# Reordered setup loads and table stores, tensor-engine warm-up matmuls, and a separate buffer for the late residual rows of a graph-attention kernel

A Trainium2 kernel in raw Bass, reviewed for correctness before it was run.

## The reference

~~~python
import numpy as np
import jax
import jax.numpy as jnp
def _softmax(x, axis=-1):
    return jax.nn.softmax(x, axis=axis)
def _gelu(x):
    return jax.nn.gelu(x, approximate=True)
def _silu(x):
    return jax.nn.silu(x)
def _sigmoid(x):
    return jax.nn.sigmoid(x)
def _layernorm(x, axis=-1, eps=1e-05):
    m = jnp.mean(x, axis=axis, keepdims=True)
    v = jnp.var(x, axis=axis, keepdims=True)
    return (x - m) / jnp.sqrt(v + eps)
def _scatter_add(tgt, idx, src, axis=0):
    return tgt.at[idx].add(src)
def _segment_sum(src, seg, n):
    return jax.ops.segment_sum(src, seg, n)
kernel_name = 'mk_gnn_resnorm_d1_gnn_r16_466f2a'
def setup_inputs(seed: int=0):
    np.random.seed(seed)
    _w = jnp.asarray
    def _rec_inputs():
        import jax
        import jax.numpy as jnp
        _gk = jax.random.key(seed)
        x = -0.000202 + 1 * jax.random.normal(jax.random.fold_in(_gk, 1), (3125, 128), jnp.float32)
        src = jax.random.randint(jax.random.fold_in(_gk, 2), (100000,), 0, 3125, jnp.int32)
        dst = jax.random.randint(jax.random.fold_in(_gk, 3), (100000,), 0, 3125, jnp.int32)
        _o = jnp.argsort(dst, stable=True)
        src = src[_o]
        dst = dst[_o]
        edge_type_5 = jax.random.randint(jax.random.fold_in(_gk, 12), (100000,), 0, 5, jnp.int32)
        return (x, src, dst, edge_type_5)
    x, src, dst, edge_type_5 = _rec_inputs()
    def _L0_gnn_setup():
        import jax, jax.numpy as jnp
        import numpy as np
        N = 3125
        E = 40000
        HIDDEN = 128
        R = 5
        HEADS = 8
        HEAD_DIM = HIDDEN // HEADS
        LN_EPS = 1e-05
        def _fused_forward(node_embeddings, W_Q, W_K, W_V, attn_bias, out_proj_w, out_proj_b, ln_gamma, ln_beta, edge_index, edge_types):
            src, dst = (edge_index[0], edge_index[1])
            n = node_embeddings.shape[0]
            x_src = node_embeddings[src]
            x_dst = node_embeddings[dst]
            scale = HEAD_DIM ** 0.5
            NEG = jnp.float32(-1000000000.0)
            out = jnp.zeros((n, HEADS, HEAD_DIM), dtype=node_embeddings.dtype)
            for r in range(R):
                mask = edge_types == r
                q = jnp.einsum('eh,khd->ekd', x_dst, W_Q[r])
                k = jnp.einsum('eh,khd->ekd', x_src, W_K[r])
                v = jnp.einsum('eh,khd->ekd', x_src, W_V[r])
                logits = (q * k).sum(-1) / scale + attn_bias[r][None, :]
                masked_logits = jnp.where(mask[:, None], logits, NEG)
                max_v = jax.ops.segment_max(masked_logits, dst, num_segments=n)
                max_v = jnp.maximum(max_v, NEG)
                exp_l = jnp.where(mask[:, None], jnp.exp(masked_logits - max_v[dst]), 0.0)
                sum_exp = jax.ops.segment_sum(exp_l, dst, num_segments=n)
                attn = exp_l / (sum_exp[dst] + 1e-12)
                out = out + jax.ops.segment_sum(attn[:, :, None] * v, dst, num_segments=n)
            out = out.reshape(n, HIDDEN)
            out = out @ out_proj_w.T + out_proj_b
            h = out + node_embeddings
            mu = h.mean(-1, keepdims=True)
            var = ((h - mu) ** 2).mean(-1, keepdims=True)
            return (h - mu) / jnp.sqrt(var + LN_EPS) * ln_gamma + ln_beta
        key = jax.random.key(seed)
        ks = jax.random.split(key, 10)
        bound = float(np.sqrt(6.0 / (HIDDEN + HEAD_DIM)))
        pbound = float(np.sqrt(1.0 / HIDDEN))
        return {'node_embeddings': jax.random.normal(ks[0], (N, HIDDEN), dtype=jnp.float32), 'edge_index': jax.random.randint(ks[1], (2, E), 0, N, dtype=jnp.int64), 'edge_types': jax.random.randint(ks[2], (E,), 0, R, dtype=jnp.int64), 'W_Q': jax.random.uniform(ks[3], (R, HEADS, HIDDEN, HEAD_DIM), minval=-bound, maxval=bound, dtype=jnp.float32), 'W_K': jax.random.uniform(ks[4], (R, HEADS, HIDDEN, HEAD_DIM), minval=-bound, maxval=bound, dtype=jnp.float32), 'W_V': jax.random.uniform(ks[5], (R, HEADS, HIDDEN, HEAD_DIM), minval=-bound, maxval=bound, dtype=jnp.float32), 'attn_bias': jnp.zeros((R, HEADS), dtype=jnp.float32), 'out_proj_w': jax.random.uniform(ks[6], (HIDDEN, HIDDEN), minval=-pbound, maxval=pbound, dtype=jnp.float32), 'out_proj_b': jax.random.uniform(ks[7], (HIDDEN,), minval=-pbound, maxval=pbound, dtype=jnp.float32), 'ln_gamma': jnp.ones((HIDDEN,), dtype=jnp.float32), 'ln_beta': jnp.zeros((HIDDEN,), dtype=jnp.float32)}
    _L0_gnn_all = _L0_gnn_setup()
    _L0_gnn_in = {k: v for k, v in _L0_gnn_all.items() if k in ('W_Q', 'W_K', 'W_V', 'attn_bias', 'out_proj_w', 'out_proj_b', 'ln_gamma', 'ln_beta')}
    del _L0_gnn_all
    return {'x': x, 'src': src, 'dst': dst, 'edge_type_5': edge_type_5, 'L0_gnn_W_Q': _L0_gnn_in['W_Q'], 'L0_gnn_W_K': _L0_gnn_in['W_K'], 'L0_gnn_W_V': _L0_gnn_in['W_V'], 'L0_gnn_attn_bias': _L0_gnn_in['attn_bias'], 'L0_gnn_out_proj_w': _L0_gnn_in['out_proj_w'], 'L0_gnn_out_proj_b': _L0_gnn_in['out_proj_b'], 'L0_gnn_ln_gamma': _L0_gnn_in['ln_gamma'], 'L0_gnn_ln_beta': _L0_gnn_in['ln_beta']}
def reference(x, src, dst, edge_type_5, L0_gnn_W_Q, L0_gnn_W_K, L0_gnn_W_V, L0_gnn_attn_bias, L0_gnn_out_proj_w, L0_gnn_out_proj_b, L0_gnn_ln_gamma, L0_gnn_ln_beta):
    import jax
    import jax.numpy as jnp
    def _L0_gnn_ref(node_embeddings, edge_index, edge_types, W_Q, W_K, W_V, attn_bias, out_proj_w, out_proj_b, ln_gamma, ln_beta):
        import jax, jax.numpy as jnp
        import numpy as np
        N = 3125
        E = 40000
        HIDDEN = 128
        R = 5
        HEADS = 8
        HEAD_DIM = HIDDEN // HEADS
        LN_EPS = 1e-05
        def _fused_forward(node_embeddings, W_Q, W_K, W_V, attn_bias, out_proj_w, out_proj_b, ln_gamma, ln_beta, edge_index, edge_types):
            src, dst = (edge_index[0], edge_index[1])
            n = node_embeddings.shape[0]
            x_src = node_embeddings[src]
            x_dst = node_embeddings[dst]
            scale = HEAD_DIM ** 0.5
            NEG = jnp.float32(-1000000000.0)
            out = jnp.zeros((n, HEADS, HEAD_DIM), dtype=node_embeddings.dtype)
            for r in range(R):
                mask = edge_types == r
                q = jnp.einsum('eh,khd->ekd', x_dst, W_Q[r])
                k = jnp.einsum('eh,khd->ekd', x_src, W_K[r])
                v = jnp.einsum('eh,khd->ekd', x_src, W_V[r])
                logits = (q * k).sum(-1) / scale + attn_bias[r][None, :]
                masked_logits = jnp.where(mask[:, None], logits, NEG)
                max_v = jax.ops.segment_max(masked_logits, dst, num_segments=n)
                max_v = jnp.maximum(max_v, NEG)
                exp_l = jnp.where(mask[:, None], jnp.exp(masked_logits - max_v[dst]), 0.0)
                sum_exp = jax.ops.segment_sum(exp_l, dst, num_segments=n)
                attn = exp_l / (sum_exp[dst] + 1e-12)
                out = out + jax.ops.segment_sum(attn[:, :, None] * v, dst, num_segments=n)
            out = out.reshape(n, HIDDEN)
            out = out @ out_proj_w.T + out_proj_b
            h = out + node_embeddings
            mu = h.mean(-1, keepdims=True)
            var = ((h - mu) ** 2).mean(-1, keepdims=True)
            return (h - mu) / jnp.sqrt(var + LN_EPS) * ln_gamma + ln_beta
        return _fused_forward(node_embeddings, W_Q, W_K, W_V, attn_bias, out_proj_w, out_proj_b, ln_gamma, ln_beta, edge_index, edge_types)
    edge_index = jnp.stack([src, dst])
    x = _layernorm(x + _L0_gnn_ref(x, edge_index, edge_type_5, L0_gnn_W_Q, L0_gnn_W_K, L0_gnn_W_V, L0_gnn_attn_bias, L0_gnn_out_proj_w, L0_gnn_out_proj_b, L0_gnn_ln_gamma, L0_gnn_ln_beta), axis=-1)
    return x
_drawn_inputs = setup_inputs
def setup_inputs(seed=0):
    import zlib
    import numpy as np
    out = dict(_drawn_inputs(seed))
    spreads = {'L0_gnn_attn_bias': (0.0, 0.8),
     'L0_gnn_ln_gamma': (1.0, 0.2),
     'L0_gnn_ln_beta': (0.0, 0.1)}
    factors = {'L0_gnn_out_proj_b': 2.891}
    for name, (base, spread) in spreads.items():
        noise = np.random.default_rng([zlib.crc32(name.encode()), seed]).standard_normal(out[name].shape)
        drawn = base * np.exp(spread * noise) if base else spread * noise
        out[name] = jnp.asarray(drawn.astype(out[name].dtype))
    for name, factor in factors.items():
        out[name] = (out[name] * factor).astype(out[name].dtype)
    return out
~~~

## The kernel before

This version passed the check below.

Parts that the change does not touch are left out, as marked.

~~~python
import concourse.bass as bass
from concourse import mybir
from contextlib import ExitStack
from dataclasses import dataclass, field
N = 3125
E = 100000
R = 5
H = 8
D = 16
C = 128
NB = 25
NQ = 196
HQ = 100
NQP = 2 * HQ
NT = 4 * NQ
KEYS = N * R
DUP_ROW = KEYS + 128
ROWS = 16128
QW = C + H
AW = C + H
NEG = -1.0e9
FAR = -1.0e30
LOW = -1.0e38
TINY = 2.0 ** -100
EPS = 1e-5
SPAN = 24
SLOTS = 64
KR = 15
OR = 4
AR = 4
MR = 3
PUT_M = range(1, 64)
PF = 3
POOL = 12000
COUNT = 12
STG = 4
G = 3
STREAM = 66
NW = STREAM
LASTW = NW - 1
QW512 = 512
GH = G * R * H
MROW = 641
F32 = mybir.dt.float32
BF16 = mybir.dt.bfloat16
I32 = mybir.dt.int32
U32 = mybir.dt.uint32
ALU = mybir.AluOpType
ACT = mybir.ActivationFunctionType
AX = mybir.AxisListType
# ... lines 51 to 69 left out
FIRST_Q = (0, 8, 16, 17)
def need(b):
    return min(m for m in range(NQ) if low_block(quad_of(m)) <= b <= last_block(quad_of(m)))
LATER_Q = sorted((b for b in range(NB) if b not in FIRST_Q), key=need)
QSTEPS = 7
for _n, _b in enumerate(LATER_Q):
    assert QSTEPS * _n + 6 <= need(_b) - 2, (_n, _b, need(_b))
class Region:
    def __init__(self, ap):
        self.ap = ap
        self.off = 0
# ... lines 81 to 100 left out
END = 193
FRONT = [*range(192), 192, 194, 196, 193, 195, 197]
IN_RING, EARLY_HOT = 183, 192
LATE = 19
LATE_ROOTS = [(4, 1), (4, 2), (5, 1), (6, 1), (5, 2), (6, 2), (7, 1), (8, 1), (7, 2), (9, 1), (8, 2), (9, 2)]
def root_count(g, k):
    return 2 * g + k if g < 4 else 9 + LATE_ROOTS.index((g, k))
VSET = counts([
# ... lines 109 to 126 left out
LIMITS = [steps_of(lambda q: 128 * (last_block(q) + 1) - 26), steps_of(lambda q: 128 * low_block(q))]
PSET = counts([("id0", 1), ("id", 1), ("pid", 1), ("io32", 1), ("io5", 1), ("ones", 1),
               ("lims", len(LIMITS[0]) + len(LIMITS[1]))])
PIECES = ((0, 2), (2, 6), (6, 13), (13, NB))
X_IN = {4: 0, 8: 1, 12: 2, 16: 3, 20: 4}
X_ADD = {s + 6: k for s, k in X_IN.items()}
# ... lines 133 to 144 left out
RING = 2048
# ... lines 146 to 159 left out
FORWARD = counts([(i, len(forward_runs(i))) for i in range(NW)])
BACKWARD = counts([(i, len(backward_runs(i))) for i in range(NW)])
SHIFT = counts([(i, len(shift_runs(i))) for i in range(NW)])
SUM = counts([(i, len(sum_runs(i))) for i in range(NW)])
TOTAL = counts([(i, len(total_runs(i))) for i in range(NW)])
NORM = counts([(i, len(norm_runs(i))) for i in range(NW)])
WEIGH = counts([(i, len(weigh_runs(i))) for i in range(NW)])
# ... lines 167 to 180 left out
SIZES = (5, 5, 5, 4, 1, 1, 1, 1, 1, 1)
LAST_FRONTS = {186: 195, 187: 196, 188: 196, 189: 197, 190: 197, 191: 197,
# ... lines 183 to 219 left out
def build(nc, x_t, x_b, w_kv, w_q, w_o, params, edges, natural, firsts, out):
    ctx = ExitStack()
    with ctx:
        def sb(name, shape, dt=F32):
            return ctx.enter_context(nc.sbuf_tensor(name, shape, dt))
        def ps(name, shape, dt=F32):
            return ctx.enter_context(nc.psum_tensor(name, shape, dt))
        def sem(name):
            return ctx.enter_context(nc.semaphore(name))
        def sems(name, n):
            return [sem(f"{name}{k}") for k in range(n)]
        KV = nc.dram_tensor("KVtab", [NB * 640, 2 * C], F32).ap()
        QT = nc.dram_tensor("Qtab", [NB * 640, QW], F32).ap()
        QF = nc.dram_tensor("Qfast", [NB * 640, 3 * C], BF16).ap()
        MX = nc.dram_tensor("MXtab", [ROWS, H], F32).ap()
        ACC = nc.dram_tensor("ACCtab", [ROWS, AW], F32).ap()
        RK = nc.dram_tensor("Ktab", [NQP, 512], BF16).ap()
        MT = nc.dram_tensor("Mtab", [NQP, 2 * MROW], BF16).ap()
# ... lines 238 to 263 left out
        LT = ps("LT", [128, 1536])
# ... lines 265 to 268 left out
        W = early.take([2, R, C])
# ... lines 270 to 309 left out
        L = room.take([NT * H])
# ... lines 311 to 318 left out
        GX = room.take([H, 128])
        gmx = room.take([H])
        ex = room.take([H])
        EV = room.take([AW])
# ... lines 323 to 326 left out
        stq = room.take([2, R, QW])
        assert room.off <= (KR + 2) * 8 * C - NT
        room = Region(pool[:, :])
        res = room.take([NB, C])
        fh = room.take([2, C])
        fst = room.take([2, 6])
        fmv = room.take([2, 2])
        fsd = room.take([2])
        feps = room.take([1])
        assert room.off <= NB * 128 + 2 * R * C
        kv = ring[:, :].rearrange("p (s j c) -> p s j c", s=KR + 2, j=4)
        room = Region(pool[:, :])
        ohr = room.take([OR, 4 * C], BF16)
        ab = room.take([4 * C], BF16)
        prod = room.take([4 * C])
        stc = room.take([R, 3, C], BF16)
        Fb = room.take([RING], parts=GH)
        Xb = room.take([RING], parts=GH)
        Sb = room.take([RING], parts=GH)
        Wb = room.take([RING], parts=GH)
        assert room.off <= POOL
        Mt = sb("Mt", [GH, 640])
        Et = sb("Et", [GH, 640])
        Tt = sb("Tt", [GH, 704])
        Yt = sb("Yt", [GH, 704])
        mk = sb("mk", [GH, MR, MROW, 2], BF16)
        carry = sb("carry", [GH, 64])
        av = sb("av", [128, AR, 4 * C])
        rkb = sb("rkb", [128, 3, 512], BF16)
        qwin = sb("qwin", [128, 2, 3 * C], BF16)
        xqT = sb("xqT", [128, 2, C])
        ohn = sb("ohn", [128, AR, 4, 32])
        ohl = sb("ohl", [128, NQ + 2 - EARLY_HOT, 4, 32])
        LW = sb("LW", [128, 3, 4, G, H])
        LX = sb("LX", [128, 4, G, H])
        LM = sb("LM", [128, 2, 4 * G, R, H])
        npid = sb("npid", [128, 1])
        one = sb("one", [128, 1])
        epst = sb("epst", [128, 1])
        tiny = sb("tiny", [128, 1])
        st = sb("st", [128, 2, 6])
        mv = sb("mv", [128, 2, 10, 2])
        sd = sb("sd", [128, 2, 10])
        vset, counted, pset = sem("vset"), sem("counted"), sem("pset")
        nat_in, typ_in, first_in, edges_in = sem("nat_in"), sem("typ_in"), sem("first_in"), sem("edges_in")
        xT_in, xb_in, clamp_in = sems("xT_in", len(PIECES)), sems("xb_in", len(X_IN)), sem("clamp_in")
        kvw_in, qw_in, small_in = sem("kvw_in"), sem("qw_in"), sem("small_in")
        k_lift, v_lift, r4_lift = sem("k_lift"), sem("v_lift"), sem("r4_lift")
        k_packed, v_packed, r4_packed = sem("k_packed"), sem("v_packed"), sem("r4_packed")
        q_lift, q4_lift = sem("q_lift"), sem("q4_lift")
        kv_stored, qf_stored = sems("kv_stored", STG), sems("qf_stored", len(FIRST_Q))
        rk_stored, mt_stored = sem("rk_stored"), sem("mt_stored")
        tick = sem("tick")
        g_fill, g_tri, tab_filled = sem("g_fill"), sem("g_tri"), sem("tab_filled")
        q_packed, q4_packed, qt_stored = sem("q_packed"), sem("q4_packed"), sem("qt_stored")
        qg_lift, qg4_lift = sem("qg_lift"), sem("qg4_lift")
        ga_vec, ga_mm, ga_in, mx_put = sem("ga_vec"), sem("ga_mm"), sem("ga_in"), sem("mx_put")
        gb_vec, gb_mm, gb_in, gb_exp, acc_put = sem("gb_vec"), sem("gb_mm"), sem("gb_in"), sem("gb_exp"), sem("acc_put")
        gc_in, gc_vec, gc_turn = sem("gc_in"), sem("gc_vec"), sem("gc_turn")
        gf_mm, gf_vec, gf_root, gf_out = sem("gf_mm"), sem("gf_vec"), sem("gf_root"), sem("gf_out")
        x_ready = sem("x_ready")
        kv_in = sems("kv_in", 6)
# ... lines 389 to 411 left out
        def fronts_until(s):
            return sum(len(v) for k, v in plan.fronts.items() if k <= s)
        def parts(ap):
            return ap.rearrange("p (r c) -> p r c", c=C)
        def lift(e, b, to, w, r0, r1):
# ... lines 417 to 465 left out
                k = plan.done[step_of[o]].index(o)
                return pp[0][:, 128 * (k + 1):128 * (k + 2)]
            return {19: pp[7][:, 0:128], 20: pp[5][:, 0:128], 21: pp[5][:, 128:256],
                    22: pp[7][:, 128:256], 23: pp[7][:, 256:384], 24: pp[5][:, 256:384]}[o]
        def hot_at(f):
            return ohn[:, f % AR, :, :] if f < EARLY_HOT else ohl[:, f - EARLY_HOT, :, :]
        def mark_nodes(e, f):
            q = quad_of(FRONT[f])
            return e.tensor_tensor(hot_at(f), reln[:, 4 * q:4 * q + 4, None].broadcast_to([128, 4, 32]),
                                   io32[:, None, :].broadcast_to([128, 4, 32]), ALU.is_equal)
        def weighed_at(f):
            if f >= IN_RING:
                return kv[:, home(FRONT[f]), :, 0:C]
            return av[:, f % AR, :].rearrange("p (j c) -> p j c", j=4)
        def sync_setup(e):
            e.dma_start(W.rearrange("p k r c -> p (k r c)"), w_kv).then_inc(kvw_in, 16)
            e.dma_start(natd.rearrange("p c e -> p (c e)"), natural[:, 0:2 * (MROW + 1)]).then_inc(nat_in, 16)
            e.dma_start(natp.rearrange("p k c e -> p (k c e)"), natural[:, 2 * (MROW + 1):]).then_inc(typ_in, 16)
            e.dma_start(first[:, :], firsts.partition_broadcast(128)).then_inc(first_in, 16)
            for g in range(G):
                e.dma_start(clamp[g * R * H:(g + 1) * R * H, :],
                            params[0:R * H].rearrange("(p c) -> p c", c=1)).then_inc(clamp_in, 16)
            for b in range(NB):
                e.wait_ge(k_packed, b + 1)
                e.wait_ge(v_packed, b + 1)
                e.wait_ge(r4_packed, b + 1)
                e.dma_start(KV[b * 640:(b + 1) * 640, :].rearrange("(p r) c -> p (r c)", r=R),
                            stg[:, b % STG, :, :].rearrange("p r c -> p (r c)")).then_inc(kv_stored[b % STG], 16)
                if b == 3:
                    e.dma_start(est.rearrange("p k t -> p (k t)"), edges).then_inc(edges_in, 16)
                if b == 12:
                    e.wait_ge(vset, VSET["relk"])
                    for c in range(2):
                        e.dma_start(RK[c * HQ:(c + 1) * HQ, :], relk[:, c, :]).then_inc(rk_stored, 16)
                        e.dma_start(MT[c * HQ:(c + 1) * HQ, :],
                                    mask[:, c, :, :].rearrange("p e k -> p (e k)")).then_inc(mt_stored, 16)
        def table_stored(e):
            for k in range(STG):
                e.wait_ge(kv_stored[k], 16 * len(range(k, NB, STG)))
        def early_made(e):
            e.wait_ge(vset, VSET["el 3"])
        def queries_stored(e):
            for n in range(len(FIRST_Q)):
                e.wait_ge(qf_stored[n], 16)
        def sync_general(e):
            e.dma_start(xs.rearrange("p b c -> p (b c)"), x_b).then_inc(xb_in[0], 16)
            e.wait_ge(g_fill, 2)
            e.dma_start(MX.rearrange("(p r) c -> p r c", p=128),
                        fillm[:, None, :].broadcast_to([128, ROWS // 128, H])).then_inc(tab_filled, 16)
            e.dma_start(ACC.rearrange("(p r) c -> p r c", p=128),
                        filla[:, None, :].broadcast_to([128, ROWS // 128, AW])).then_inc(tab_filled, 16)
            for b in range(NB):
                e.wait_ge(q_packed, b + 1)
# ... lines 519 to 535 left out
        def sync_fast(e):
            kq = [e.alloc_register(f"kq{m}") for m in range(8)]
            def load_keys(m):
# ... lines 539 to 542 left out
                q = quad_of(m)
                e.dma_start(rkb[:, m % 3, :], RK[q:q + 1, :].partition_broadcast(128)).then_inc(rk_in[m % 3], 16)
            def load_q(m):
                q = quad_of(m)
                for b in range(low_block(q), last_block(q) + 1):
                    if b in FIRST_Q:
                        e.wait_ge(qf_stored[FIRST_Q.index(b)], 16)
                    else:
                        n = LATER_Q.index(b)
                        e.wait_ge(tq_stored[n % 2], 16 * (n // 2 + 1))
                if m >= 2:
                    e.wait_ge(q_expanded, m - 1)
# ... lines 555 to 561 left out
            def load_masks(i):
                if i == 0:
                    e.wait_ge(mt_stored, 2 * 16)
                if i >= MR:
                    e.wait_ge(full_sum, TOTAL[i - MR])
                for g in range(G):
                    q = STREAM * g + i
                    e.dma_start(mk[g * R * H:(g + 1) * R * H, i % MR, :, :].rearrange("p e k -> p (e k)"),
                                MT[q:q + 1, :].partition_broadcast(R * H)).then_inc(mask_in[i % MR], 16)
            def put_early(n):
                e.wait_ge(vset, VSET[f"el {n}"])
# ... lines 573 to 587 left out
            for s in range(plan.steps):
                n = s // QSTEPS
                if s % QSTEPS == 6 and n < len(LATER_Q):
                    b = LATER_Q[n]
                    e.wait_ge(qcut, 6 * (n + 1))
                    e.dma_start(QF[b * 640:(b + 1) * 640, :].rearrange("(p r) c -> p (r c)", r=R),
                                stc[:, :, :, :].rearrange("p r m c -> p (r m c)")).then_inc(tq_stored[n % 2], 16)
                if s + 3 < NQ:
                    load_keys(s + 3)
# ... lines 597 to 613 left out
            for n in (len(LATER_Q) - 2, len(LATER_Q) - 1):
                e.wait_ge(tq_stored[n % 2], 16 * (n // 2 + 1))
            for k in range(len(X_IN)):
                e.wait_ge(xb_in[k], 16)
        def sync(e):
            sync_setup(e)
            with e.If(way(e)):
                sync_general(e)
            with e.Else():
                sync_fast(e)
                queries_stored(e)
            table_stored(e)
            e.wait_ge(rk_stored, 2 * 16)
            e.wait_ge(mt_stored, 2 * 16)
            e.wait_ge(clamp_in, G * 16)
        def scalar_setup(e):
            for k, (lo, hi) in enumerate(PIECES):
                e.dma_start(xT[:, lo * 128:hi * 128], x_t[:, lo * 128:hi * 128]).then_inc(xT_in[k], 16)
                if k == 1:
                    e.dma_start(wq.rearrange("p r c -> p (r c)"), w_q).then_inc(qw_in, 16)
            e.dma_start(small[:, :], params.partition_broadcast(128)).then_inc(small_in, 16)
            e.dma_start(woT[:, :], w_o).then_inc(small_in, 16)
            for b in range(NB):
                e.wait_ge(k_lift, b + 1)
                if b >= STG:
                    e.wait_ge(kv_stored[b % STG], 16 * (b // STG))
                e.activation(stg[:, b % STG, 0:4, 0:C], parts(pp[b % 2][:, :]), ACT.Copy).then_inc(k_packed, 1)
                e.wait_ge(v_lift, b + 1)
                e.activation(stg[:, b % STG, 0:4, C:2 * C], parts(pp[2 + b % 2][:, :]), ACT.Copy).then_inc(v_packed, 1)
                e.wait_ge(r4_lift, b + 1)
                e.activation(stg[:, b % STG, 4, :], pp[4 + b % 2][:, 0:2 * C], ACT.Copy).then_inc(r4_packed, 1)
        def scalar_general(e):
            early_made(e)
            for b in range(NB):
                e.wait_ge(qg_lift, b + 1)
# ... lines 649 to 659 left out
        def scalar_fast(e):
# ... lines 661 to 673 left out
            def take_q(s):
                n, turn = divmod(s, QSTEPS)
                if turn < 6 and n < len(LATER_Q):
# ... lines 677 to 679 left out
                    if n >= 1:
                        e.wait_ge(tq_stored[(n - 1) % 2], 16 * ((n - 1) // 2 + 1))
                    e.activation(stc[:, r0:r1, part, :], parts(pp[1][:, 0:(r1 - r0) * C]), ACT.Copy).then_inc(qcut, 1)
            def exp_shift(i):
# ... lines 684 to 688 left out
            def keep_turned(i):
                e.wait_ge(below, SHIFT[i])
                e.activation(carry[:, :], LT[0:GH, 448:512], ACT.Copy).then_inc(carried, 1)
            def put_masks(i):
                e.wait_ge(mask_in[i % MR], 48 * (i // MR + 1))
# ... lines 694 to 756 left out
        def vector_setup(e):
            e.wait_ge(nat_in, 16)
            e.tensor_copy(fd[:, :, :], natd[:, :, :]).then_inc(vset, 1)
            e.wait_ge(vset, VSET["fd"])
            e.tensor_tensor(mask[:, :, 0:641, 0], fd[:, :, 1:642], fd[:, :, 0:641], ALU.is_equal).then_inc(vset, 1)
            e.tensor_tensor(differ[:, :, 0:641], fd[:, :, 1:642], fd[:, :, 0:641], ALU.not_equal).then_inc(vset, 1)
            e.wait_ge(vset, VSET["differ"])
            e.tensor_scalar(mask[:, :, 0:641, 1], differ[:, :, 0:641], LOW, TINY, ALU.mult, ALU.add).then_inc(vset, 1)
            e.wait_ge(typ_in, 16)
            e.tensor_tensor(reld[:, :, :], natp[:, 0, :, :], fd[:, :, 129:130].broadcast_to([HQ, 2, 512]),
                            ALU.subtract).then_inc(vset, 1)
            e.wait_ge(vset, VSET["reld"])
            e.scalar_tensor_tensor(reld[:, :, :], reld[:, :, :], 5.0, natp[:, 1, :, :], ALU.mult, ALU.add).then_inc(vset, 1)
            e.tensor_scalar(pad[:, :, :], natp[:, 0, :, :], float(N), -1000.0, ALU.is_ge, ALU.mult).then_inc(vset, 1)
            e.wait_ge(vset, VSET["pad"])
            e.tensor_tensor(relk[:, :, :], pad[:, :, :], reld[:, :, :], ALU.add).then_inc(vset, 1)
            e.wait_ge(first_in, 16)
            e.tensor_copy(n0f[:, :], first[:, :]).then_inc(vset, 1)
            e.wait_ge(vset, VSET["n0f"])
            e.tensor_copy(n0m[0:1, 0:192].rearrange("p (i g) -> p g i", g=G),
# ... lines 777 to 779 left out
            e.tensor_copy(n0m[0:1, 196:198], n0f[0:1, STREAM:2 * STREAM + 1:STREAM]).then_inc(vset, 1)
            e.wait_ge(vset, VSET["n0m"])
            e.tensor_scalar(kbm[:, :], n0m[:, :], 5.0, None, ALU.mult).then_inc(vset, 1)
            e.scalar_tensor_tensor(junk[:, :, 0:641], fd[:, :, 1:642], 1.0, fd[:, :, 0:641], ALU.mult, ALU.is_lt,
                                   accum_out=viol[:, 0:1]).then_inc(vset, 1)
            e.wait_ge(vset, VSET["v1"])
            e.scalar_tensor_tensor(junk[:, :, 0:512], fd[:, :, 65:577], 1.0, fd[:, :, 129:641], ALU.mult, ALU.is_equal,
                                   accum_out=viol[:, 1:2]).then_inc(vset, 1)
            e.tensor_tensor(viol[:, 2:4], fd[:, :, 640], fd[:, :, 129], ALU.subtract).then_inc(vset, 1)
            e.wait_ge(vset, VSET["v3"])
            e.tensor_scalar(viol[:, 2:4], viol[:, 2:4], float(SPAN), None, ALU.is_gt).then_inc(vset, 1)
            e.wait_ge(qw_in, 16)
            e.tensor_scalar(wq[:, :, :], wq[:, :, :], 0.25, None, ALU.mult).then_inc(vset, 1)
            e.wait_ge(pset, PSET["id"])
            e.tensor_scalar(negb[:, :], ident[:, :], -1.0, None, ALU.mult).then_inc(vset, 1)
            e.wait_ge(edges_in, 16)
            e.scalar_tensor_tensor(kvi[:, :], est[:, 1, 0:NT], 5.0, est[:, 2, 0:NT], ALU.mult, ALU.add).then_inc(vset, 1)
            e.scalar_tensor_tensor(keyf[:, :], est[:, 0, 0:NT], 5.0, est[:, 2, 0:NT], ALU.mult, ALU.add).then_inc(vset, 1)
            e.tensor_tensor(reln[:, :].rearrange("p (q j) -> p q j", j=4),
                            est[:, 0, 0:4 * G * STREAM].rearrange("p (q j) -> p q j", j=4),
                            n0f[:, 0:G * STREAM, None].broadcast_to([128, G * STREAM, 4]), ALU.subtract).then_inc(vset, 1)
            e.wait_ge(vset, VSET["reln"])
            e.wait_ge(pset, PSET["io32"])
            for f in range(EARLY_HOT, NQ + 2):
                mark_nodes(e, f).then_inc(vset, 1)
            e.wait_ge(pset, PSET["io5"])
            e.memset(pen[:, NW, :, :, :], 0.0).then_inc(vset, 1)
            e.tensor_tensor(pen[:, 0:NW, :, :, :].rearrange("p i j g r -> p g (i j) r"),
                            est[:, 2, 0:4 * G * STREAM].rearrange("p (g t) -> p g t", g=G)[:, :, :, None].broadcast_to(
                                [128, G, 4 * STREAM, R]),
                            io5[:, None, None, :].broadcast_to([128, G, 4 * STREAM, R]), ALU.not_equal).then_inc(vset, 1)
            e.wait_ge(vset, VSET["pen0"])
            e.tensor_tensor(pen[:, NW, :, 0:2, :].rearrange("p j g r -> p g j r"),
                            est[:, 2, 4 * STREAM:12 * STREAM].rearrange("p (g t) -> p g t", g=2)[:, :, 0:4, None].broadcast_to(
                                [128, 2, 4, R]),
                            io5[:, None, None, :].broadcast_to([128, 2, 4, R]), ALU.not_equal).then_inc(vset, 1)
            e.tensor_reduce(sel[:, :, :], ident[0:GH, 0:GH].rearrange("p (g r h) -> p g h r", g=G, r=R), AX.X,
                            ALU.add).then_inc(vset, 1)
            e.wait_ge(vset, VSET["pen2"])
            e.tensor_scalar(pen[:, :, :, :, :], pen[:, :, :, :, :], FAR, None, ALU.mult).then_inc(vset, 1)
            e.wait_ge(pset, PSET["lims"])
            e.tensor_tensor(v196[0:1, 0, :], n0f[0:1, 0:NQ], lims[0:1, 0, :], ALU.is_gt).then_inc(vset, 1)
            e.tensor_tensor(v196[0:1, 1, :], n0f[0:1, 0:NQ], lims[0:1, 1, :], ALU.is_lt).then_inc(vset, 1)
# ... lines 823 to 826 left out
            e.wait_ge(vset, VSET["tot"])
            e.tensor_scalar(tot[0:1, 1:2], tot[0:1, 1:2], float(512 * NQP - E - 64), None, ALU.not_equal).then_inc(vset, 1)
            e.wait_ge(vset, VSET["tot1"])
            e.tensor_reduce(tot[0:1, 5:6], tot[0:1, 0:5], AX.X, ALU.add).then_inc(vset, 1)
            e.wait_ge(vset, VSET["totr"])
            e.tensor_scalar(flag[:, :], tot[0:1, 5:6], 0.0, None, ALU.is_gt).then_inc(vset, 1)
            e.wait_ge(pset, PSET["pid"])
            e.tensor_scalar(npid[:, :], pid[:, :], -1.0, None, ALU.mult).then_inc(vset, 1)
            e.memset(one[:, :], 1.0).then_inc(vset, 1)
            e.memset(epst[:, :], EPS).then_inc(vset, 1)
# ... lines 837 to 839 left out
            e.wait_ge(clamp_in, G * 16)
            e.tensor_scalar(clamp[:, :], clamp[:, :], -1.0, NEG, ALU.mult, ALU.add).then_inc(vset, 1)
            e.memset(aggT[:, :], 0.0).then_inc(vset, 1)
            e.wait_ge(small_in, 2 * 16)
            e.tensor_tensor(beb2[:, :], beb[:, :], bob[:, :], ALU.subtract).then_inc(vset, 1)
            def early_queries(n):
                e.wait_ge(q_lift, n + 1)
# ... lines 847 to 860 left out
        def vector_general(e):
            KR_, LB0, LB1, TT = pp[0][:, 0:128], pp[1], pp[2], pp[3][:, 0:AW]
            e.wait_ge(pset, PSET["pid"])
            early_made(e)
            e.memset(fillm[:, :], NEG).then_inc(g_fill, 1)
            e.memset(filla[:, :], 0.0).then_inc(g_fill, 1)
            for s in range(2):
                e.wait_ge(small_in, 2 * 16)
                e.tensor_copy(stq[:, s, :, C:QW], bb[:, :, :]).then_inc(g_fill, 1)
            e.tensor_copy(keyi[:, :], keyf[:, :]).then_inc(g_fill, 1)
# ... lines 871 to 878 left out
            with e.Fori(0, NT) as i:
# ... lines 880 to 883 left out
                e.wait_ge(ga_mm, i * 2 + 1)
                e.tensor_scalar(ne[:, :], KR_, gkc[:, 0:1], FAR, ALU.not_equal, ALU.mult).then_inc(ga_vec, 1)
                e.tensor_scalar(eq[:, :], KR_, gkc[:, 0:1], None, ALU.is_equal).then_inc(ga_vec, 1)
                e.wait_ge(ga_vec, i * 21 + 5)
                e.tensor_tensor(tmp[:, :], eq[:, :], tri[:, :], ALU.mult).then_inc(ga_vec, 1)
                e.wait_ge(ga_vec, i * 21 + 6)
                e.tensor_reduce(dup[:, :], tmp[:, :], AX.X, ALU.add).then_inc(ga_vec, 1)
# ... lines 891 to 893 left out
                e.wait_ge(ga_vec, i * 21 + 9)
                e.tensor_tensor(wf[:, :], wf[:, :], dup[:, :], ALU.mult).then_inc(ga_vec, 1)
                e.wait_ge(ga_vec, i * 21 + 10)
                e.tensor_tensor(wf[:, :], wf[:, :], gkc[:, :], ALU.add).then_inc(ga_vec, 1)
# ... lines 898 to 979 left out
        def vector_fast(e):
# ... lines 981 to 1058 left out
            def weigh(f):
# ... lines 1060 to 1067 left out
                e.tensor_tensor(
                    weighed_at(f).rearrange("p j (h d) -> p j h d", d=D),
                    kv[:, home(m), :, C:2 * C].rearrange("p j (h d) -> p j h d", d=D),
                    bank_of(i)[:, 32 * g:32 * g + 32].rearrange("p (j h) -> p j h", j=4)[:, :, :, None].broadcast_to(
                        [128, 4, H, D]), ALU.mult).then_inc(weighed, 1)
            def norm_sum(i):
                base = reach(i, "weigh")[0]
# ... lines 1075 to 1107 left out
            def sums(i):
# ... lines 1109 to 1112 left out
                for k, (a, b) in enumerate(sum_runs(i)):
                    if i or k:
                        e.wait_ge(run_sum, (SUM[i - 1] if i else 0) + k)
                    e.tensor_tensor_scan(
                        at_ring(Sb, i, a, b, 64), sum_mask(i, a, b), Et[:, a - base:b - base],
                        at_ring(Sb, i, a - 1, a, 64) if i or k else 0.0, ALU.mult, ALU.add).then_inc(run_sum, 1)
            def first_stats(o):
                e.wait_ge(resid, o + 1)
                if o:
                    e.wait_ge(mean1, 2 * o)
                e.bn_stats(st[:, 0, :], hb[:, o % 10, :]).then_inc(mean1, 1)
                e.wait_ge(mean1, 2 * o + 1)
                e.bn_aggr(mv[:, 0, o % 10, :], st[:, 0, :]).then_inc(mean1, 1)
            def scaled(o):
                y = hb[:, o % 10, :]
                e.wait_ge(root_done, root_count(group(o), 1))
                e.scalar_tensor_tensor(y, y, mv[:, 0, o % 10, 0:1], gab[:, :], ALU.subtract, ALU.mult).then_inc(n1_done, 1)
            def with_features(o):
                y = hb[:, o % 10, :]
                e.wait_ge(n1_done, o + 1)
                if o >= LATE:
                    e.wait_ge(late_x, o - LATE + 1)
                e.scalar_tensor_tensor(y, y, sd[:, 0, o % 10:o % 10 + 1], xs[:, plan.order[o], :], ALU.mult,
                                       ALU.add).then_inc(g1_done, 1)
            def with_beta(o):
                y = hb[:, o % 10, :]
                e.wait_ge(g1_done, o + 1)
                e.tensor_tensor(y, y, beb2[:, :], ALU.add).then_inc(g2_done, 1)
            def second_stats(o):
                if o < LATE:
                    e.wait_ge(g2_done, o + 1)
                else:
                    e.wait_ge(g1_done, o + 1)
                if o:
                    e.wait_ge(mean2, o)
                e.bn_stats(st[:, 1, :], hb[:, o % 10, :]).then_inc(stat2, 1)
            def second_mean(o):
                e.wait_ge(stat2, o + 1)
                e.bn_aggr(mv[:, 1, o % 10, :], st[:, 1, :]).then_inc(mean2, 1)
            def result(o):
                m = o % 10
                e.wait_ge(root_done, root_count(group(o), 2))
                e.tensor_scalar(hb[:, m, :], hb[:, m, :], mv[:, 1, m, 0:1], sd[:, 1, m:m + 1], ALU.subtract,
                                ALU.mult).then_inc(n2_done, 1)
            for s in range(END):
                o = plan.norm1.get(s)
# ... lines 1159 to 1164 left out
                for d in plan.done.get(s - 1, []):
                    e.wait_ge(x_ready, len(X_ADD))
                    residual(d)
                if s in X_ADD:
# ... lines 1169 to 1327 left out
        def gpsimd_setup(e):
            e.memset(ident[:, :], 0.0).then_inc(pset, 1)
            e.wait_ge(pset, PSET["id0"])
            e.affine_select(out=ident[:, :], in_=ident[:, :], compare_op=ALU.not_equal, fill=1.0, base=0,
                            pattern=[[-1, 128]], channel_multiplier=1).then_inc(pset, 1)
            e.iota(pid[:, :], [[0, 1]], base=0, channel_multiplier=1,
                   allow_small_or_imprecise_dtypes=True).then_inc(pset, 1)
            e.iota(io32[:, :], [[1, 32]], base=0, channel_multiplier=0,
                   allow_small_or_imprecise_dtypes=True).then_inc(pset, 1)
            e.iota(io5[:, :], [[1, R]], base=0, channel_multiplier=0,
                   allow_small_or_imprecise_dtypes=True).then_inc(pset, 1)
            e.memset(ones[:, :], 1.0).then_inc(pset, 1)
            for k in range(2):
                for lo, hi, value in LIMITS[k]:
                    e.memset(lims[0:1, k, lo:hi], float(value)).then_inc(pset, 1)
        def gpsimd_general(e):
            early_made(e)
# ... lines 1345 to 1369 left out
        def gpsimd_fast(e):
            for m in range(NQ):
                if m == 0:
                    table_stored(e)
                if m == 10:
                    queries_stored(e)
                if m >= 3:
                    e.wait_ge(q_expanded, m - 2)
                if m >= KR:
                    e.wait_ge(weighed, m - KR + 1)
                    e.wait_ge(q_times_k, m - KR + 1)
                if m >= 6:
                    e.wait_ge(kv_in[m % 6], 64 * (m // 6))
                q = quad_of(m)
                for j in range(4):
                    e.indirect_dma_start(
                        kv[:, home(m), j, :], None, KV,
                        bass.IndirectOffsetOnAxis(kvi[:, 4 * q + j:4 * q + j + 1], 0)).then_inc(kv_in[m % 6], 16)
            def with_beta(o):
                e.wait_ge(resid, o + 1)
                x = xs[:, plan.order[o], :]
                e.tensor_tensor(x, x, beb2[:, :], ALU.add).then_inc(late_x, 1)
            for o in range(LATE, NB):
                with_beta(o)
        def gpsimd(e):
            gpsimd_setup(e)
            with e.If(way(e)):
                gpsimd_general(e)
            with e.Else():
                gpsimd_fast(e)
        def projects_until(s):
            return sum(len(v) for k, v in plan.done.items() if k <= s)
        def tensor_setup(e):
            e.wait_ge(kvw_in, 16)
            for b in range(NB):
                for k, (lo, _) in enumerate(PIECES):
                    if b == lo:
                        e.wait_ge(xT_in[k], 16)
                if b >= 2:
                    e.wait_ge(k_packed, b - 1)
                lift(e, b, pp[b % 2][:, :], W[:, 0, :, :], 0, 4).then_inc(k_lift, 1)
                if b >= 2:
                    e.wait_ge(v_packed, b - 1)
                lift(e, b, pp[2 + b % 2][:, :], W[:, 1, :, :], 0, 4).then_inc(v_lift, 1)
                if b >= 2:
                    e.wait_ge(r4_packed, b - 1)
                lift(e, b, pp[4 + b % 2][:, 0:C], W[:, 0, :, :], 4, 5)
                lift(e, b, pp[4 + b % 2][:, C:2 * C], W[:, 1, :, :], 4, 5).then_inc(r4_lift, 1)
                if b == COUNT:
                    e.wait_ge(vset, VSET["v3r"])
                    e.wait_ge(pset, PSET["ones"])
                    e.matmul(pp[7][0:1, 256:260], ones[0:HQ, :], viol[:, :], start=True, stop=True).then_inc(counted, 1)
            e.wait_ge(vset, VSET["tot"])
            for n, q in enumerate(FIRST_Q):
                if n >= 2:
                    e.wait_ge(vset, VSET[f"eb {n - 2}"])
                lift(e, q, pp[6 + n % 2][:, :], wq, 0, 4).then_inc(q_lift, 1)
                if n < 2:
                    e.wait_ge(r4_packed, NB - 1 + n)
                lift(e, q, pp[5 - n % 2][:, 0:C], wq, 4, 5).then_inc(q4_lift, 1)
        def tensor_general(e):
            KR_, LB0, LB1, TT = pp[0][:, 0:128], pp[1], pp[2], pp[3][:, 0:AW]
# ... lines 1432 to 1434 left out
            for b in range(NB):
                if b >= 2:
                    e.wait_ge(q_packed, b - 1)
                lift(e, b, pp[b % 2][:, :], wq, 0, 4).then_inc(qg_lift, 1)
                if b >= 2:
                    e.wait_ge(q4_packed, b - 1)
                lift(e, b, pp[2 + b % 2][:, 0:C], wq, 4, 5).then_inc(qg4_lift, 1)
            e.wait_ge(q_packed, NB)
            e.wait_ge(q4_packed, NB)
            with e.Fori(0, NT) as i:
                e.wait_ge(ga_vec, i * 21 + 1)
                e.matmul(KR_, gkc[:, 0:1].broadcast_to([128, 128]), ident[:, :], start=True, stop=True).then_inc(ga_mm, 1)
                e.wait_ge(ga_vec, i * 21 + 16)
                for h in range(H):
# ... lines 1449 to 1451 left out
            with e.Fori(0, NT) as i:
                e.wait_ge(gb_vec, i * 8 + 1)
                e.matmul(KR_, gkc[:, 0:1].broadcast_to([128, 128]), ident[:, :], start=True, stop=True).then_inc(gb_mm, 1)
                e.wait_ge(gb_vec, i * 8 + 7)
                e.matmul(TT, eq[:, :], EV[:, :], start=True, stop=True).then_inc(gb_mm, 1)
            for b in range(NB):
                e.wait_ge(gc_vec, 9 * b + 8)
                e.transpose(pp[4][:, 0:128], cg[:, :], ident[:, :]).then_inc(gc_turn, 1)
            e.wait_ge(gc_vec, 9 * NB)
            e.wait_ge(small_in, 2 * 16)
            for b in range(NB):
                e.wait_ge(gf_vec, 1 + (13 * (b - 1) + 1 if b else 0))
                e.matmul(pp[6][:, 0:128], aggT[:, b * 128:(b + 1) * 128], woT[:, :], start=True,
                         stop=True).then_inc(gf_mm, 1)
        def tensor_fast(e):
            def queries(m):
# ... lines 1468 to 1522 left out
            def make_q(n, turn):
                half, part = divmod(turn, 3)
                r0, r1 = (0, 4) if half == 0 else (4, R)
                P = pp[1][:, 0:(r1 - r0) * C]
# ... lines 1527 to 1627 left out
def kernel(**inputs):
# ... lines 1629 to 1655 left out
    args = [nc.dram_tensor(n, a.shape, mybir.dt.from_np(a.dtype), kind="ExternalInput").ap() for n, a in arrays.items()]
    args.append(nc.dram_tensor("out_0", (N, C), F32, kind="ExternalOutput").ap())
# ... lines 1658 to 1661 left out
~~~

## The change

The change shortens the setup phase. The key half of the weights arrives on its own semaphore so projections can start early, the bulky edge and index loads are spread between the KV table stores, and two identity matmuls run on the tensor engine while the first loads are in flight. In the tail, GpSimd adds the beta correction for the last six node blocks into a separate buffer laid over the finished query staging area. It therefore no longer waits for each block's residual before touching the features.

~~~diff
--- before.py
+++ after.py
@@ -31,9 +31,9 @@
 MR = 3
 PUT_M = range(1, 64)
 PF = 3
 POOL = 12000
-COUNT = 12
+COUNT = 21
 STG = 4
 G = 3
 STREAM = 66
 NW = STREAM
@@ -338,8 +338,9 @@
         room = Region(pool[:, :])
         ohr = room.take([OR, 4 * C], BF16)
         ab = room.take([4 * C], BF16)
         prod = room.take([4 * C])
+        x_late = room.ap[:, room.off:room.off + (NB - LATE) * C].rearrange("p (o c) -> p o c", c=C)
         stc = room.take([R, 3, C], BF16)
         Fb = room.take([RING], parts=GH)
         Xb = room.take([RING], parts=GH)
         Sb = room.take([RING], parts=GH)
@@ -369,9 +370,9 @@
         sd = sb("sd", [128, 2, 10])
         vset, counted, pset = sem("vset"), sem("counted"), sem("pset")
         nat_in, typ_in, first_in, edges_in = sem("nat_in"), sem("typ_in"), sem("first_in"), sem("edges_in")
         xT_in, xb_in, clamp_in = sems("xT_in", len(PIECES)), sems("xb_in", len(X_IN)), sem("clamp_in")
-        kvw_in, qw_in, small_in = sem("kvw_in"), sem("qw_in"), sem("small_in")
+        kvw_in, qw_in, small_in = sems("kvw_in", 2), sem("qw_in"), sem("small_in")
         k_lift, v_lift, r4_lift = sem("k_lift"), sem("v_lift"), sem("r4_lift")
         k_packed, v_packed, r4_packed = sem("k_packed"), sem("v_packed"), sem("r4_packed")
         q_lift, q4_lift = sem("q_lift"), sem("q4_lift")
         kv_stored, qf_stored = sems("kv_stored", STG), sems("qf_stored", len(FIRST_Q))
@@ -477,12 +478,10 @@
             if f >= IN_RING:
                 return kv[:, home(FRONT[f]), :, 0:C]
             return av[:, f % AR, :].rearrange("p (j c) -> p j c", j=4)
         def sync_setup(e):
-            e.dma_start(W.rearrange("p k r c -> p (k r c)"), w_kv).then_inc(kvw_in, 16)
-            e.dma_start(natd.rearrange("p c e -> p (c e)"), natural[:, 0:2 * (MROW + 1)]).then_inc(nat_in, 16)
-            e.dma_start(natp.rearrange("p k c e -> p (k c e)"), natural[:, 2 * (MROW + 1):]).then_inc(typ_in, 16)
-            e.dma_start(first[:, :], firsts.partition_broadcast(128)).then_inc(first_in, 16)
+            for k in range(2):
+                e.dma_start(W[:, k, :, :].rearrange("p r c -> p (r c)"), w_kv[:, k * R * C:(k + 1) * R * C]).then_inc(kvw_in[k], 16)
             for g in range(G):
                 e.dma_start(clamp[g * R * H:(g + 1) * R * H, :],
                             params[0:R * H].rearrange("(p c) -> p c", c=1)).then_inc(clamp_in, 16)
             for b in range(NB):
@@ -490,16 +489,24 @@
                 e.wait_ge(v_packed, b + 1)
                 e.wait_ge(r4_packed, b + 1)
                 e.dma_start(KV[b * 640:(b + 1) * 640, :].rearrange("(p r) c -> p (r c)", r=R),
                             stg[:, b % STG, :, :].rearrange("p r c -> p (r c)")).then_inc(kv_stored[b % STG], 16)
+                if b == 1:
+                    e.dma_start(natd.rearrange("p c e -> p (c e)"), natural[:, 0:2 * (MROW + 1)]).then_inc(nat_in, 16)
                 if b == 3:
-                    e.dma_start(est.rearrange("p k t -> p (k t)"), edges).then_inc(edges_in, 16)
-                if b == 12:
+                    e.dma_start(natp.rearrange("p k c e -> p (k c e)"), natural[:, 2 * (MROW + 1):]).then_inc(typ_in, 16)
+                    e.dma_start(first[:, :], firsts.partition_broadcast(128)).then_inc(first_in, 16)
+                if b in (6, 8, 10):
+                    k = b // 2 - 3
+                    e.dma_start(est[:, k, :], edges[:, k * 4 * NQP:(k + 1) * 4 * NQP]).then_inc(edges_in, 16)
+                if b == 17:
                     e.wait_ge(vset, VSET["relk"])
                     for c in range(2):
                         e.dma_start(RK[c * HQ:(c + 1) * HQ, :], relk[:, c, :]).then_inc(rk_stored, 16)
-                        e.dma_start(MT[c * HQ:(c + 1) * HQ, :],
-                                    mask[:, c, :, :].rearrange("p e k -> p (e k)")).then_inc(mt_stored, 16)
+                if b in (18, 20):
+                    c = b // 2 - 9
+                    e.dma_start(MT[c * HQ:(c + 1) * HQ, :],
+                                mask[:, c, :, :].rearrange("p e k -> p (e k)")).then_inc(mt_stored, 16)
         def table_stored(e):
             for k in range(STG):
                 e.wait_ge(kv_stored[k], 16 * len(range(k, NB, STG)))
         def early_made(e):
@@ -628,10 +635,9 @@
             e.wait_ge(clamp_in, G * 16)
         def scalar_setup(e):
             for k, (lo, hi) in enumerate(PIECES):
                 e.dma_start(xT[:, lo * 128:hi * 128], x_t[:, lo * 128:hi * 128]).then_inc(xT_in[k], 16)
-                if k == 1:
-                    e.dma_start(wq.rearrange("p r c -> p (r c)"), w_q).then_inc(qw_in, 16)
+            e.dma_start(wq.rearrange("p r c -> p (r c)"), w_q).then_inc(qw_in, 16)
             e.dma_start(small[:, :], params.partition_broadcast(128)).then_inc(small_in, 16)
             e.dma_start(woT[:, :], w_o).then_inc(small_in, 16)
             for b in range(NB):
                 e.wait_ge(k_lift, b + 1)
@@ -791,9 +797,9 @@
             e.wait_ge(qw_in, 16)
             e.tensor_scalar(wq[:, :, :], wq[:, :, :], 0.25, None, ALU.mult).then_inc(vset, 1)
             e.wait_ge(pset, PSET["id"])
             e.tensor_scalar(negb[:, :], ident[:, :], -1.0, None, ALU.mult).then_inc(vset, 1)
-            e.wait_ge(edges_in, 16)
+            e.wait_ge(edges_in, 3 * 16)
             e.scalar_tensor_tensor(kvi[:, :], est[:, 1, 0:NT], 5.0, est[:, 2, 0:NT], ALU.mult, ALU.add).then_inc(vset, 1)
             e.scalar_tensor_tensor(keyf[:, :], est[:, 0, 0:NT], 5.0, est[:, 2, 0:NT], ALU.mult, ALU.add).then_inc(vset, 1)
             e.tensor_tensor(reln[:, :].rearrange("p (q j) -> p q j", j=4),
                             est[:, 0, 0:4 * G * STREAM].rearrange("p (q j) -> p q j", j=4),
@@ -1129,12 +1135,13 @@
                 e.scalar_tensor_tensor(y, y, mv[:, 0, o % 10, 0:1], gab[:, :], ALU.subtract, ALU.mult).then_inc(n1_done, 1)
             def with_features(o):
                 y = hb[:, o % 10, :]
                 e.wait_ge(n1_done, o + 1)
+                x = xs[:, plan.order[o], :]
                 if o >= LATE:
                     e.wait_ge(late_x, o - LATE + 1)
-                e.scalar_tensor_tensor(y, y, sd[:, 0, o % 10:o % 10 + 1], xs[:, plan.order[o], :], ALU.mult,
-                                       ALU.add).then_inc(g1_done, 1)
+                    x = x_late[:, o - LATE, :]
+                e.scalar_tensor_tensor(y, y, sd[:, 0, o % 10:o % 10 + 1], x, ALU.mult, ALU.add).then_inc(g1_done, 1)
             def with_beta(o):
                 y = hb[:, o % 10, :]
                 e.wait_ge(g1_done, o + 1)
                 e.tensor_tensor(y, y, beb2[:, :], ALU.add).then_inc(g2_done, 1)
@@ -1384,14 +1391,13 @@
                 for j in range(4):
                     e.indirect_dma_start(
                         kv[:, home(m), j, :], None, KV,
                         bass.IndirectOffsetOnAxis(kvi[:, 4 * q + j:4 * q + j + 1], 0)).then_inc(kv_in[m % 6], 16)
-            def with_beta(o):
-                e.wait_ge(resid, o + 1)
-                x = xs[:, plan.order[o], :]
-                e.tensor_tensor(x, x, beb2[:, :], ALU.add).then_inc(late_x, 1)
+            for n in (len(LATER_Q) - 2, len(LATER_Q) - 1):
+                e.wait_ge(tq_stored[n % 2], 16 * (n // 2 + 1))
+            e.wait_ge(x_ready, len(X_ADD))
             for o in range(LATE, NB):
-                with_beta(o)
+                e.tensor_tensor(x_late[:, o - LATE, :], xs[:, plan.order[o], :], beb2[:, :], ALU.add).then_inc(late_x, 1)
         def gpsimd(e):
             gpsimd_setup(e)
             with e.If(way(e)):
                 gpsimd_general(e)
@@ -1399,16 +1405,22 @@
                 gpsimd_fast(e)
         def projects_until(s):
             return sum(len(v) for k, v in plan.done.items() if k <= s)
         def tensor_setup(e):
-            e.wait_ge(kvw_in, 16)
+            e.wait_ge(pset, PSET["id"])
+            for k in (4, 3):
+                e.matmul(LT[:, 0:k * C].rearrange("p (r c) -> p r c", c=C), ident[:, :],
+                         ident[:, None, :].broadcast_to([128, k, 128]), start=True, stop=True)
+            e.wait_ge(kvw_in[0], 16)
             for b in range(NB):
                 for k, (lo, _) in enumerate(PIECES):
                     if b == lo:
                         e.wait_ge(xT_in[k], 16)
                 if b >= 2:
                     e.wait_ge(k_packed, b - 1)
                 lift(e, b, pp[b % 2][:, :], W[:, 0, :, :], 0, 4).then_inc(k_lift, 1)
+                if b == 0:
+                    e.wait_ge(kvw_in[1], 16)
                 if b >= 2:
                     e.wait_ge(v_packed, b - 1)
                 lift(e, b, pp[2 + b % 2][:, :], W[:, 1, :, :], 0, 4).then_inc(v_lift, 1)
                 if b >= 2:
~~~

## The check

The check is the build for the chip, then a run in the instruction-level simulator with its race detector on. The run must end, and the outputs must be finite and agree with the reference within bounds. The ways it can end:

A. it passes
B. a data race: two accesses to the same memory (SBUF, PSUM or DRAM) that nothing orders, a PSUM bank conflict among them
C. a semaphore race: a wait that different increments can meet, or an increment or clear that is not ordered with a wait and can change what the wait sees
D. deadlock or hang: instructions wait on each other for ever, whether the build finds the cycle, the simulator stops, or the run times out
E. NaN or inf turns up in an output or on the way
F. wrong values: finite, but they differ from the reference by more than the check allows
G. a read of memory that was never written or still holds another tile's data, or an access out of bounds
H. the build refuses the kernel: no space, an operand or instruction that the hardware rules do not allow, or a check of the builder such as low-precision accumulation
I. the chip stops the program with an error

## The review, before the run

**Late feature buffer, the place that deserves the least trust.** `x_late` takes (25-19)·128 = 768 floats from the offset where `stc` begins. `stc` is 5·3·128 bf16, or 960 floats, so the alias stays inside it.
- ScalarE writes `stc` under `qcut`. Sync waits for `qcut` before the QF store, and that store increments `tq_stored`.
- There are 21 later blocks. GpSimd waits for n=19 (`tq_stored[1]` ≥ 160) and n=20 (`tq_stored[0]` ≥ 176). These are the final totals, so the last read of `stc` has finished.
- `take_q` stops at `n < len(LATER_Q)`, so nothing refills `stc` later.
- Dropping the `resid` wait is sound. GpSimd no longer writes `xs`, so it and the residual both only read it.
- `x_ready` ≥ 5 covers all feature pieces.
- `beb2` is ordered before the add through `queries_stored`, since those stores follow the vector setup's `el n` counts.
- VectorE reads slot `o - LATE` after `late_x` ≥ o-LATE+1. The value is the same `xs + beb2` as before.

**Warm-up matmuls.** They wait for `PSET["id"]`, so `ident` is complete.
- The outputs are 512 and 384 fp32 columns at the start of `LT`, within one bank.
- `LT` has three banks and `pp` spans eight views, so this bank is almost certainly a `pp` view as well. Every first consumer there waits on a later TensorE increment.
- Matmuls complete in program order, as the Trainium skill's TensorE page states. The r4 lifts already rely on this, because only the second carries `r4_lift`.
- Later groups that set `start=True` clear the leftover bits. The values left behind are finite.

**Split weights.** `W[:, 0]` is covered by `kvw_in[0]`. `kvw_in[1]` is awaited before the first V lift, and so before the r4 lift that reads both halves. The slices are 640 columns on each side.

**Edges.** For b = 6, 8, 10, k is 0, 1, 2. Each piece is 4·NQP = 800 columns, which agrees with 512·200/128. Three increments of 16 meet the single wait `3 * 16`, which is the final total. The declaration of `est` is not shown, but its reads reach column 792 and the padding check uses `512 * NQP`.

**Deadlock.**
- VectorE up to `relk` needs `natd` (b=1) and `natp` (b=3). Up to `v3r` it also needs `first` (b=3).
- Sync's wait at b=17 and TensorE's at b=21 therefore depend only on earlier issues.
- VectorE's edge wait needs sync to pass b=10, which nothing downstream blocks.
- Store 17 is issued before the `relk` wait, so ScalarE's staging reuse at b=21 is not held in a cycle.
- `tot` needs `counted` from b=21, and TensorE waits for `tot` only after the loop.

**Later RK and MT stores.** c is 0 and 1 at b=18 and b=20, and the `relk` wait covers the mask writes. `load_masks(0)` still requires both MT increments.
- The doubt is the early memory that holds `mask` and `relk`, whose allocation is not shown. MT's second half is now issued after KV store 20, and ScalarE's last staging wait covers only stores up to 20.
- - The Trainium skill's DMA page says completion is not FIFO per issuing engine, so likely the earlier position gave no semaphore ordering to lose.
- `Fb` and the buffers derived from it consume masks through `mask_in`, hence after `mt_stored`. The early part of the fast pool appears to overlay `xT`, judging from the size assertion.

**Space and reads.** `x_late` adds no SBUF allocation, and there is one more semaphore. All of `x_late` is written before it is read. The moved `wq` load still has its `qw_in` wait.

Chances: A 82%, B 8%, C 2%, D 3%, E 1%, F 1%, G 1%, H 2%, I 0%.

Forecast: A

## The result

The version passed the check. It also gave the right result on a Trainium2 chip.

## Which parts matter

Each of these was run through the same check:

- the change without its part at lines 494 to 501 (from `if b == 3:`) of the kernel before: deadlocked ("DeadlockException: Deadlock detected! / simulate(): machine quiescent with 55 timeline(s) still parked — deadlock: /   core 0 I-111: parked on SemWait { wait: SyncWait { sync_type: semaphore, id: 100, ant_name: Some("vset"), wait_mode: sem_ge_imm, wait_value: Some(8), wait_reg: None }, receive_overhead_ns: 0 }")
- the change without its part at lines 1133 to 1393 (from `if o >= LATE:`) of the kernel before: passed the check

## Why

The version passed the check and gave the right result on a Trainium2 chip. Two runs with a part left out bear on the cause. The rest is reading.

**Every moved load must still be issued before the wait that needs it, or from a queue that is not held behind that wait.** VectorE's setup increments `vset` four times, then runs `e.wait_ge(typ_in, 16)`. The increments for the two `reld` steps, `pad` and `relk` bring the count to 8. In the new code, sync issues `natd` at b=1, and `natp` and `first` at b=3. Its `e.wait_ge(vset, VSET["relk"])` comes at b=17.

The run without lines 494 to 501 shows the failure. The head of `sync_setup` no longer loads `natd`, `natp` or `first`, and the part that reissues them is missing; it begins with the `if b == 1:` lines inserted before `if b == 3:`. In that code, sync's `relk` wait stands at b=12 of its store loop. VectorE's `nat_in` wait, its first, and its `typ_in` wait both stand before the `relk` increment. Sync waits for VectorE, and VectorE waits for a load that nothing issues. The tool's parked wait, `vset` with `wait_value: Some(8)`, fits this count. That version also starves `e.wait_ge(edges_in, 3 * 16)`, because only one increment of 16 remains. Placing `natp` after the `relk` wait would close the same trap (not run).

**Edges.** For b = 6, 8, 10 the index k is 0, 1, 2, with 800 columns each. One wait takes the full total of 48. The DMA page of the Trainium skill says an intermediate value does not tell which bytes have landed. The old wait of 16 would therefore have let VectorE read unfinished pieces (not run).

**Weights.** `kvw_in` is now two semaphores, one per half. The second is awaited before the first V lift, and so before the r4 lift, which reads both halves.

**Table stores.** `mask` is complete before `relk` in VectorE's order, so the wait at b=17 also covers the MT stores at b=18 and b=20. `c = b // 2 - 9` gives 0 and 1. `load_masks(0)` waits for `2 * 16`, which is both halves.

**Late features.** `x_late` uses 6·128 = 768 floats over `stc`, which holds 960. GpSimd waits for n=19 (160) and n=20 (176), the final totals of the two `tq_stored` semaphores. The n=20 wait orders its writes directly after the last store's read of `stc`; the printed lines do not show whether the gather's `q_expanded` waits would order them without it (not run). With `LATE = 17` the view would need 1024 floats and run into `Fb` (not run). The run with the uses of this buffer left out also passed, so the check accepts both schemes.

**Warm-up.** `e.wait_ge(pset, PSET["id"])` makes `ident` complete. The outputs are 512 and 384 columns of one bank. Later lifts are issued by the same engine, and their readers wait on increments attached to those lifts. Starting without the `pset` wait would read `ident` while GpSimd writes it (not run).

**Not settled.** The passing run does not show whether `COUNT = 21` was needed. By the lines shown, `v3r` needs only loads issued by b=3, so 12 could stall TensorE but closes no cycle in those lines (not run). What lies over `mask` and `relk` later is in lines left out. For that, the pass with the race detector on is the evidence. No run says whether both branches of `way(e)` were exercised.

## On a chip

The result line reports one right result on a Trainium2 chip, so the path taken there is covered for that run. Nothing shown says which branch of `way(e)` ran in either place. Nothing shown repeats the run under other DMA completion timings, so the later MT stores and the reuse of `stc` rest on the semaphore waits in the code.

## The review in hindsight

The forecast was right. The deciding step was the deadlock trace: "Sync's wait at b=17 and TensorE's at b=21 therefore depend only on earlier issues." The run without lines 494 to 501 bears out the part about sync's wait. Once the moved loads were never issued, a wait for `vset` 8 stayed parked, and in the printed lines that wait is sync's.

The review named the late feature buffer as the place deserving least trust and closed it with the final `tq_stored` totals and the 768 of 960 floats. The run with that part left out passed too, so the evidence neither singles that buffer out nor contradicts the argument.

One step is weaker than the others. For the MT stores the review argued that "the earlier position gave no semaphore ordering to lose." That does not show that the move removes no guarantee from the queue. It does not name the first later write over `mask` or what orders it after `mt_stored`. The allocation needed for that is left out, and the review said so and kept 8% on a race.

## What to carry to other kernels

When loads are moved into a loop that also contains waits, list for each wait the loads its producer needs and check that they are issued before that wait, or from a queue that is not held behind it. A load removed from the head and not reissued leaves both engines parked, as the run without that part shows. When one load is split into several on one semaphore, the wait must rise to the full total, because a partial DMA count does not tell which bytes have landed.
